# A change to a kernel

A Trainium2 kernel in raw Bass. Each change is traced through the code before it is run; then its result is given, and at the end why.

## The inputs

From the reference program:

~~~python
kernel_name = 'mk_decoder_postln_d1_seqx_r4_c0ace6'
~~~

The reference program's inputs, by name, type and shape:

~~~text
x: float32 [4, 512, 256]
ctx_512: float32 [4, 1024, 128]
L0_attn_Wq: float32 [256, 1024]
L0_attn_Wk: float32 [256, 1024]
L0_attn_Wv: float32 [256, 1024]
L0_attn_Wo: float32 [1024, 256]
L0_attn_bo: float32 [256]
L0_xattn_Wk: float32 [256, 256]
L0_xattn_bk: float32 [256]
L0_xattn_Wq: float32 [256, 256]
L0_xattn_bq: float32 [256]
L0_xattn_Wv: float32 [256, 256]
L0_xattn_bv: float32 [256]
L0_xattn_Wck: float32 [128, 256]
L0_xattn_bck: float32 [256]
L0_xattn_Wcq: float32 [256, 256]
L0_xattn_bcq: float32 [256]
L0_xattn_Wcv: float32 [128, 256]
L0_xattn_bcv: float32 [256]
L0_xattn_Wp: float32 [256, 256]
L0_xattn_bp: float32 [256]
L0_ffn_w1: float32 [1024, 256]
L0_ffn_conv_w: float32 [1024, 1, 3]
L0_ffn_conv_b: float32 [1024]
L0_ffn_w2: float32 [256, 1024]
~~~

## The kernel

This version passes the check below. Parts that the changes do not touch are left out, as marked.

~~~python
from contextlib import ExitStack
import concourse.bass as bass
from concourse import mybir
ALU = mybir.AluOpType
ACT = mybir.ActivationFunctionType
AX = mybir.AxisListType
F32 = mybir.dt.float32
F32R = mybir.dt.float32r
BF16 = mybir.dt.bfloat16
F16 = mybir.dt.float16
P = 128
B, S, D = 4, 512, 256
CTX, CD = 1024, 128
H = 16
TT = S // P
KT = D // P
BANK = 512
HID = 1024
HC = HID // P
GRP = 4
ROUND = 12582912.0
EPS = 1e-5
NEG = -1.0e30
class Signal:
    def __init__(self, sem, per_batch, ahead=0):
        self.sem, self.per_batch, self.ahead = sem, per_batch, ahead
    def wait(self, eng, b, n):
        eng.wait_ge(self.sem, b * self.per_batch + (self.ahead + n))
class Attention:
    def __init__(self, name, dh, keys, causal, lag, ring, by_vector, sem):
        self.name, self.dh, self.keys, self.causal = name, dh, keys, causal
        self.lag, self.ring = lag, ring
        self.scale = dh ** -0.5
        self.wide = dh == 64
        self.kt = keys // P
        self.rows = 2 * dh if self.wide else 3 * dh
        self.vcols = 3 * dh + 1
        self.ocols = dh + 1 if self.wide else 3 * dh + 1
        if causal:
            self.units = [[(0, 0)], [(1, 0), (3, 384)], [(2, 0)]]
            self.widths = [512, 512, 256]
            self.row_units = [[(3, 0, 0), (2, 1, 0), (0, 1, 384)], [(1, 2, 0)]]
            self.row_at = {0: 0, 1: 1}
            self.max_at = 0
            self.neg_at = 0
            self.out_at = 2
        else:
            self.units = [[(j, 0)] for j in range(self.kt)]
            self.widths = [512] * self.kt
            self.row_units = [[(i, 2 * (i % 2), 0)] for i in range(TT)]
            self.row_at = {0: 0, 2: 1, 4: 2, 6: 3}
            self.max_at = 5
            self.neg_at = 5
            self.out_at = 4
        self.U, self.R = len(self.units), len(self.row_units)
        self.by_vector = by_vector
        self.nv = len(by_vector)
        self.np = self.U - self.nv
        self.loads = 7 if self.wide else 3
        U, R = self.U, self.R
        self.loaded = [Signal(sem(f"{name}_loaded{s}"), 4 * 16 * self.loads) for s in range(GRP)]
        self.max_rows = [Signal(sem(f"{name}_max_rows{s}"), 4 * 32) for s in range(GRP)]
        self.row_ready = Signal(sem(f"{name}_row_ready"), H * R)
        self.row_read = Signal(sem(f"{name}_row_read"), H * R, 2)
        self.maxed = Signal(sem(f"{name}_maxed"), H)
        self.max_turned = Signal(sem(f"{name}_max_turned"), H)
        self.negated = Signal(sem(f"{name}_negated"), H)
        self.scored = Signal(sem(f"{name}_scored"), H * U)
        self.exped = Signal(sem(f"{name}_exped"), H * U, 2)
        self.split_v = Signal(sem(f"{name}_split_v"), H * self.nv)
        self.split_p = Signal(sem(f"{name}_split_p"), H * self.np)
        self.summed = Signal(sem(f"{name}_summed"), H * U, ring)
        self.stored = Signal(sem(f"{name}_stored"), H, 2)
    def blocks(self, u):
        out = []
        for j, c in self.units[u]:
            for qt in range(j if self.causal else 0, TT):
                out.append((j, qt, c + (qt - (j if self.causal else 0)) * P))
        return out
def owners(units, who):
    count, out = {}, []
    for n in range(units):
        w = who(n)
        count[w] = count.get(w, 0) + 1
        out.append((w, count[w]))
    return out
def decoder_layer(nc, a, out):
    ctx = ExitStack()
    with ctx:
        def sb(name, shape, dt, scope=ctx):
            return scope.enter_context(nc.sbuf_tensor(name, shape, dt))
        def sem(name):
            return ctx.enter_context(nc.semaphore(name))
        def sig(name, per_batch, ahead=0):
            return Signal(sem(name), per_batch, ahead)
# ... lines 96 to 105 left out
        rows = sb("bias_rows", [P, 4, D], F32)
# ... lines 107 to 122 left out
        osum = sb("osum", [P, 2, TT, 16], F32)
        p_self = sb("p_self", [P, 4, BANK], F32)
        pl_self = sb("pl_self", [P, 4, BANK], F16)
        ks2 = sb("ks2", [P, GRP, S], F32R)
        arena = ExitStack()
        qh, ql, kh, kl = (sb(n, [P, 8, S], F32R, arena) for n in ("qh", "ql", "kh", "kl"))
        arena.close()
        arena = ExitStack()
        y1t = sb("y1t", [P, 8, S], F32, arena)
        arena.close()
        arena = ExitStack()
# ... lines 134 to 138 left out
        stage = sb("stage", [P, 4, 2, S], F32R, arena)
# ... lines 140 to 143 left out
        arena = ExitStack()
# ... lines 145 to 157 left out
        arena = ExitStack()
# ... lines 159 to 173 left out
        v64 = sb("v64", [P, H, TT, 193], BF16, vroom)
# ... lines 175 to 181 left out
        sroom = ExitStack()
        wq, wk, wv = (sb(n, [P, KT, H * 64], F32, sroom) for n in ("wq", "wk", "wv"))
        sroom.close()
        sroom = ExitStack()
        qs1, ks1, qs2 = (sb(n, [P, GRP, S], F32R, sroom) for n in ("qs1", "ks1", "qs2"))
        sroom.close()
        sroom = ExitStack()
        qsd = sb("qsd", [64, GRP, S], F32R, sroom)
        ksd = sb("ksd", [64, GRP, CTX], F32R, sroom)
        sroom.close()
        s_held = sb("s_held", [P, 6 * 1024], F32)
        del s_held
        vs64 = sb("vs64", [P, GRP, TT, 193], BF16)
        vs64_room = vs64
# ... lines 196 to 199 left out
        vs16 = sb("vs16", [P, GRP, CTX // P, 49], BF16, yroom)
        yroom.close()
        y1 = sb("y1", [P, TT, H * 64], F32)
        ps = ctx.enter_context(nc.psum_tensor("ps", [P, 4, BANK], F32))
        ps_s = ctx.enter_context(nc.psum_tensor("ps_s", [P, 2, BANK], F32))
        ps_o = ctx.enter_context(nc.psum_tensor("ps_o", [P, 2, BANK], F32))
        scratch = {n: nc.dram_tensor(f"{n}_stack", (H, 48, c), F32).ap()
                   for n, c in (("q", S), ("k", S), ("cq", S), ("ck", CTX))}
        wide = Attention("wide", 64, S, True, 2, 4, (0,), sem)
        near = Attention("near", 16, S, True, 2, 4, (0,), sem)
        cross = Attention("cross", 16, CTX, False, 4, 8, (1, 4, 7), sem)
        wide.v_src, near.v_src, cross.v_src = v64, v16, vc16
# ... lines 212 to 225 left out
        st_out = [sig(f"st_out{s}", 48 * (3 if s < 2 else 2), 48) for s in range(4)]
# ... lines 227 to 235 left out
        hq_done, out_done = sig("hq_done", 2), sig("out_done", 1)
        block = ctx.enter_context(nc.Block())
        everyone = (wide, near, cross)
        def stacks(k):
            return (qs1, ks1) if k.wide else (qsd, ksd)
        def vslots(k):
            return vs64 if k.wide else vs16
        def probs(k):
            return (p_cross, pl_cross) if k is cross else (p_self, pl_self)
        def ysum(k):
            return y1 if k.wide else (y2 if k is near else y3)
        def upper(t):
            return t.bitcast(BF16).rearrange("p (n two) -> p n two", two=2)[:, :, 1]
        def groups(eng, b, body):
            with eng.Fori(0, H // GRP - 1) as g:
                body(g, eng.snap(b * (H // GRP) + g), False)
            body(H // GRP - 1, eng.snap(b * (H // GRP) + (H // GRP - 1)), True)
        def v_dst(m, part):
            t = vc16 if m < 4 else v16
            at = 2 * (m if m < 4 else m - 4)
            return t[:, :, at:at + 2, 16 * part:16 * part + 16].rearrange("p h t d -> p t h d")
        def v_view(m):
            return vrest[:, m % 2, :].rearrange("p (t h d) -> p t h d", t=2, d=16)
        @block.sync
        def _(eng):
# ... lines 261 to 269 left out
            assert len(setup) == SETUP_LOADS
            for dst, src in setup:
                eng.dma_start(dst, src, allow_slow_non_contiguous=True).then_inc(i_loads, 16)
            def load_group(k, i, g_at, v_at):
                s = i % GRP
                dst = k.loaded[s].sem
                if k.wide:
                    half = slice(64 * (i % 2), 64 * (i % 2) + 64)
                    c = g_at * 2 + i // 2
                    at = bass.ds(c, 1)
                    for to, frm in ((qs1[0:64, s, :], qh), (qs1[64:128, s, :], ql), (qs2[0:64, s, :], qh),
                                    (ks1[0:64, s, :], kh), (ks1[64:128, s, :], kh), (ks2[0:64, s, :], kl)):
                        eng.dma_start(to.bitcast(F32).unsqueeze(1), frm[half, at, :].bitcast(F32)).then_inc(dst, 16)
                else:
                    at = bass.ds(g_at * GRP + i, 1)
                    qn, kn = ("q", "k") if k is near else ("cq", "ck")
                    eng.dma_start(qsd[0:48, s, :].bitcast(F32),
                                  scratch[qn][at].rearrange("a r n -> (a r) n")).then_inc(dst, 16)
                    eng.dma_start(ksd[0:48, s, 0:k.keys].bitcast(F32),
                                  scratch[kn][at].rearrange("a r n -> (a r) n")).then_inc(dst, 16)
                at = bass.ds(g_at * GRP + i, 1)
                eng.dma_start(vslots(k)[:, s, 0:k.kt, :].unsqueeze(1), k.v_src[:, at, :, :]).then_inc(dst, 16)
            def max_row(k, i):
                s = i % GRP
                q, r = (qs2, 64) if k.wide else (qsd, 48)
                for part in range(2):
                    eng.dma_start(q[r + part:r + part + 1, s, :].bitcast(F32).rearrange("o (a n) -> o a n", a=TT),
                                  nm[:, s, part, :].bitcast(F32)).then_inc(k.max_rows[s].sem, 16)
            def attend(k, b):
                for i in range(GRP):
                    load_group(k, i, 0, 0)
                k.negated.wait(eng, b, 1)
                max_row(k, 0)
                def body(g, n, last):
                    neg = [eng.snap(n * GRP + (i + 2)) for i in range(GRP)]
                    done = [eng.snap(n * (GRP * k.U) + (k.ring + (i + 1) * k.U)) for i in range(GRP)]
                    for i in range(GRP):
                        if not last or i < GRP - 1:
                            eng.wait_ge(k.negated.sem, neg[i])
                            max_row(k, i + 1)
                        if not last:
                            eng.wait_ge(k.summed.sem, done[i])
                            eng.nop()
                            load_group(k, i + GRP, g, g)
                groups(eng, b, body)
            with eng.Fori(0, B) as b:
                eng.wait_ge(cross.summed.sem, eng.snap(b * cross.summed.per_batch + cross.ring))
# ... lines 317 to 328 left out
                eng.nop()
                eng.wait_ge(p1_dve.sem, lo)
                eng.nop()
                attend(wide, b)
                sm = eng.snap(b * wide.summed.per_batch + (wide.ring + H * wide.U))
                eng.wait_ge(wide.summed.sem, sm)
                for n, name in (("wxck", "L0_xattn_Wck"), ("wxcv", "L0_xattn_Wcv")):
                    eng.dma_start(wx[n][:], a[name]).then_inc(wx_in.sem, 16)
# ... lines 337 to 340 left out
                for n, (which, c, half) in enumerate(STAGED):
                    s = n % 4
                    eng.wait_ge(st_lo.sem, los[n])
                    parts = (0, 1, 0) if which in ("q", "cq") else (0, 0, 1)
                    for r, part in enumerate(parts):
                        eng.dma_start(scratch[which][8 * c:8 * c + 8, 16 * r:16 * r + 16, half * S:half * S + S],
                                      stage[:, s, part, :].bitcast(F32)).then_inc(st_out[s].sem, 16)
                outs = [eng.snap(b * st_out[s].per_batch + st_out[s].ahead + st_out[s].per_batch) for s in range(4)]
                ucs = eng.snap(b * u_c.per_batch + (u_c.ahead + 6))
                for s in range(4):
                    eng.wait_ge(st_out[s].sem, outs[s])
                    eng.nop()
                eng.wait_ge(u_c.sem, ucs)
                eng.nop()
                attend(near, b)
                sm = eng.snap(b * near.summed.per_batch + (near.ring + H * near.U))
                eng.wait_ge(near.summed.sem, sm)
                eng.nop()
                attend(cross, b)
            eng.wait_ge(y_out.sem, y_out.ahead + B * 16)
        @block.tensor
        def _(eng):
            eng.wait_ge(i_sums, 2)
            eng.wait_ge(i_consts, CONSTS)
            eng.matmul(ps[:, 0, 0:2], ones[:, :], wsum[:, :], start=True, stop=True).then_inc(i_total, 1)
            for n in range(8):
                if n == 0:
# ... lines 368 to 381 left out
            def free(b, own, n, act, dve):
                if n >= 4:
                    who, count = own[n - 4]
                    (act if who == "act" else dve).wait(eng, b, count)
            def turn(bank, src, n=4):
                for j in range(n):
                    mm = eng.transpose(bank[:, j * P:(j + 1) * P], src(j), ident[:, :])
                return mm
            def attend(k, b):
                q, kk = stacks(k)
                vs = vslots(k)
                pr, pl = probs(k)
                U, R = k.U, k.R
                def row_unit(n, i, r):
                    if r == 0:
                        eng.wait_ge(k.loaded[i % GRP].sem, (n + (i // GRP + 1)) * (16 * k.loads))
                    eng.wait_ge(k.row_read.sem, n * (GRP * R) + (i * R + r - 1 + k.row_read.ahead))
                    s = i % GRP
                    for qt, bank, c in k.row_units[r]:
                        spans = [(0, P * (qt + 1))] if k.causal else [(0, BANK), (BANK, BANK)]
                        for x, (k0, w) in enumerate(spans):
                            mm = eng.matmul(ps[:, bank + x, c:c + w], q[0:k.rows, s, qt * P:(qt + 1) * P],
                                            kk[0:k.rows, s, k0:k0 + w], start=True, stop=True)
                        if k.causal:
                            mm = eng.matmul(ps[:, bank, c + qt * P:c + (qt + 1) * P], identb[:, :], mask_q[:, :],
                                            start=False, stop=True, skip_group_check=True)
                    mm.then_inc(k.row_ready.sem, 1)
                def turn_max(n, i):
                    eng.wait_ge(k.maxed.sem, n * GRP + (i + 1))
                    if k.causal:
                        dst = ps[0:TT, 3, 0:P]
                    else:
                        eng.wait_ge(k.stored.sem, n * GRP + (i - 1 + k.stored.ahead))
                        dst = ps_o[0:TT, i % 2, 384:384 + P]
                    eng.transpose(dst, mx[:, i % GRP, :], ident[:, :]).then_inc(k.max_turned.sem, 1)
                def score(n, i, u):
                    if u == 0:
                        eng.wait_ge(k.max_rows[i].sem, (n + 1) * 32)
                    eng.wait_ge(k.exped.sem, n * (GRP * U) + (i * U + u - 1 + k.exped.ahead))
                    bank = (i * U + u) % 2
                    for j, c in k.units[u]:
                        q0 = j * P if k.causal else 0
                        w = S - q0
                        dst = ps_s[:, bank, c:c + w]
                        if k.wide:
                            eng.matmul(dst, ks1[:, i, j * P:(j + 1) * P], qs1[:, i, q0:S], start=True, stop=False)
                            mm = eng.matmul(dst, ks2[0:66, i, j * P:(j + 1) * P], qs2[0:66, i, q0:S],
                                            start=False, stop=True)
                        else:
                            mm = eng.matmul(dst, ksd[0:50, i, j * P:(j + 1) * P], qsd[0:50, i, q0:S],
                                            start=True, stop=True)
                        if k.causal:
                            mm = eng.matmul(ps_s[:, bank, c:c + P], identb[:, :], mask_k[:, :],
                                            start=False, stop=True, skip_group_check=True)
                    mm.then_inc(k.scored.sem, 1)
                def weigh(n, i, u):
# ... lines 438 to 440 left out
                    else:
                        at = [x for x in range(U) if x not in k.by_vector].index(u)
                        eng.wait_ge(k.split_p.sem, n * (GRP * k.np) + (i * k.np + at + 1))
                    if u == 0:
                        eng.wait_ge(k.stored.sem, n * GRP + (i - 1 + k.stored.ahead))
# ... lines 446 to 469 left out
                turn_max(n0, 0)
                def body(g, n, last):
                    for t in range(GRP * U + k.lag):
                        i, u = divmod(t, U)
                        if t < GRP * U:
                            score(n, i, u)
                            if u == k.max_at and k.causal and (not last or i < GRP - 1):
                                turn_max(n, i + 1)
                            if u in k.row_at and (not last or i < 2):
                                row_unit(n, i + 2, k.row_at[u])
                        if t >= k.lag:
                            weigh(n, (t - k.lag) // U, (t - k.lag) % U)
                        if t < GRP * U and u == k.max_at and not k.causal and (not last or i < GRP - 1):
                            turn_max(n, i + 1)
# ... lines 484 to 486 left out
            with eng.Fori(0, B) as b:
# ... lines 488 to 511 left out
                for n in range(N2):
                    free(b, own2, n, p2_act, p2_dve)
                    bank = ps[:, n % 4, :]
                    if n < 8:
                        if n == 0:
                            wide.stored.wait(eng, b, H)
                        mm = turn(bank, lambda t, n=n: y1[:, t, n * P:(n + 1) * P])
                    elif n < 10:
# ... lines 520 to 566 left out
                attend(near, b)
                near.stored.wait(eng, b, H)
                attend(cross, b)
                for n in range(N3):
# ... lines 571 to 615 left out
        def _(eng):
# ... lines 617 to 619 left out
            for n in range(8):
# ... lines 621 to 624 left out
                else:
                    dst = w2t[:, 2 * (n - 4):2 * (n - 4) + 2, :].rearrange("p c n -> p (c n)")
                eng.activation(dst, src, ACT.Copy).then_inc(i_kept, 1)
            def attend(k, b):
                pr, _ = probs(k)
                def body(g, n, last):
                    for i in range(GRP):
                        for u in range(k.U):
                            t = i * k.U + u
                            w = k.widths[u]
                            eng.wait_ge(k.scored.sem, n * (GRP * k.U) + (t + 1))
                            eng.wait_ge(k.summed.sem, n * (GRP * k.U) + (t + 1))
                            eng.activation(pr[:, t % k.ring, 0:w], ps_s[:, t % 2, 0:w], ACT.Exp, scale=k.scale)\
                               .then_inc(k.exped.sem, 1)
                groups(eng, b, body)
            def norm_sd(b, n):
                ln_var.wait(eng, b, n)
                eng.activation(sd[:, :], mv[:, :, 1], ACT.Sqrt, bias=eps[:, 0:1]).then_inc(ln_sd.sem, 1)
            with eng.Fori(0, B) as b:
                for n in range(2):
                    p1.wait(eng, b, n + 1)
                    eng.activation(xt[:, n, :], ps[:, n, :], ACT.Copy).then_inc(p1_act.sem, 1)
                def v_mid(v):
                    p1_dve.wait(eng, b, v + 1)
                    t, half = divmod(v, 2)
                    eng.activation(v64[:, 8 * half:8 * half + 8, t, 65:129],
                                   r1[:, v % 2, :].rearrange("p (h d) -> p h d", d=64), ACT.Copy).then_inc(v_b.sem, 1)
                for v in range(8):
                    p1.wait(eng, b, 3 + v)
# ... lines 654 to 660 left out
                for n in range(16):
                    p1.wait(eng, b, 11 + n)
                    c, which = divmod(n, 2)
                    eng.activation((kh if which else qh)[:, c, :], ps[:, (n + 10) % 4, :], ACT.Copy)\
                       .then_inc(qk_hi.sem, 1)
                attend(wide, b)
                for n in (0, 2, 4, 6):
                    p2.wait(eng, b, n + 1)
                    eng.activation(y1t[:, n, :], ps[:, n % 4, :], ACT.Copy).then_inc(p2_act.sem, 1)
                for n in (10, 11):
                    p2.wait(eng, b, n + 1)
                    eng.activation(ct[:, (n - 10) * S:(n - 9) * S], ps[:, n % 4, :], ACT.Copy).then_inc(p2_act.sem, 1)
                def stage_hi(m, n):
                    which, c, half = STAGED[m]
                    p2.wait(eng, b, n + 1)
                    st_out[m % 4].wait(eng, b, 48 * (m // 4))
                    eng.activation(stage[:, m % 4, 0, :], ps[:, n % 4, :], ACT.Identity,
                                   bias=cols[:, COLS[which], c:c + 1]).then_inc(st_hi.sem, 1)
                def v_parts(m):
                    if m < 6:
                        u_f.wait(eng, b, m + 1)
                        eng.activation(v_dst(m, 0), v_view(m), ACT.Copy).then_inc(u_a.sem, 1)
                    if m:
                        u_r.wait(eng, b, m)
                        eng.activation(v_dst(m - 1, 1), v_view(m - 1), ACT.Copy).then_inc(u_b.sem, 1)
                norm_sd(b, 1)
                for m in range(4):
# ... lines 688 to 690 left out
                for n in (20, 21):
                    p2.wait(eng, b, n + 1)
                    eng.activation(xt[:, n - 20, :], ps[:, n % 4, :], ACT.Copy).then_inc(p2_act.sem, 1)
                for m in range(4):
                    stage_hi(4 + m, 22 + m)
# ... lines 696 to 701 left out
                for n in (0, 1):
                    p3.wait(eng, b, n + 1)
                    eng.activation(xt[:, n, :], ps[:, n % 4, :], ACT.Copy).then_inc(p3_act.sem, 1)
                norm_sd(b, 2)
                for n in (4, 5):
# ... lines 707 to 709 left out
                p3.wait(eng, b, 7)
                eng.activation(tokscale[:, :], ps[:, 2, :], ACT.Copy).then_inc(p3_act.sem, 1)
                def silu(c):
                    conved.wait(eng, b, c + 1)
                    eng.activation(ht[:, c, :], conv[:, c % 2, :], ACT.Silu).then_inc(silued.sem, 1)
                    silued.wait(eng, b, c + 1)
                    maxed.wait(eng, b, c - 1)
                    eng.activation(habs[:, c % 2, :], ht[:, c, :], ACT.Abs).then_inc(absed.sem, 1)
# ... lines 718 to 724 left out
                p3.wait(eng, b, 17)
                eng.activation(tokscale[:, :], ps[:, 0, :], ACT.Copy).then_inc(p3_act.sem, 1)
                norm_sd(b, 3)
                out_done.wait(eng, b, 1)
# ... lines 729 to 731 left out
        def _(eng):
            for k in everyone:
                eng.sem_inc(k.row_read.sem, k.row_read.ahead)
                eng.sem_inc(k.stored.sem, k.stored.ahead)
            eng.sem_inc(maxed.sem, maxed.ahead)
            eng.memset(eps[:, :], EPS)
            eng.memset(ks2[64:96, :, :].bitcast(F32), 1.0)
            eng.drain()
            eng.wait_ge(i_loads, 16 * SETUP_LOADS)
            for n, w in enumerate((w1n, w2n)):
                eng.tensor_reduce(wsum[:, n:n + 1], w[:].rearrange("p c n -> p (c n)"), AX.X, ALU.add,
                                  apply_absolute_value=True).then_inc(i_sums, 1)
            eng.wait_ge(i_total, 1)
            eng.tensor_scalar(wscale[:, :], ps[:, 0, 0:2], 1.0 / (HID * D), 1e-5, ALU.mult, ALU.max)
# ... lines 746 to 748 left out
            for n, (w, q) in enumerate(((w1n, w1q), (w2n, w2q))):
# ... lines 750 to 752 left out
                eng.drain()
                eng.tensor_scalar(q[:], w[:], ROUND, None, ALU.subtract).then_inc(i_wq, 1)
            def attend(k, b):
                pr, pl = probs(k)
                U, R = k.U, k.R
                y = ysum(k)
                def row_max(n, i, r):
                    eng.wait_ge(k.row_ready.sem, n * (GRP * R) + (i * R + r + 1))
                    for qt, bank, c in k.row_units[r]:
                        w = P * (qt + 1) if k.causal else CTX
                        src = ps[:, bank:bank + 2, :].rearrange("p a n -> p (a n)") if not k.causal else ps[:, bank, :]
                        op = eng.tensor_reduce(mx[:, i % GRP, qt:qt + 1], src[:, c:c + w], AX.X, ALU.max)
                    op.then_inc(k.row_read.sem, 1)
                    if r == R - 1:
                        eng.drain().then_inc(k.maxed.sem, 1)
                def negate(n, i):
                    eng.wait_ge(k.max_turned.sem, n * GRP + (i + 1))
                    src = ps[0:TT, 3, 0:P] if k.causal else ps_o[0:TT, i % 2, 384:384 + P]
                    s = i % GRP
                    eng.tensor_scalar(nm[:, s, 0, :], src, -1.0, None, ALU.mult)
                    eng.drain()
                    eng.scalar_tensor_tensor(out=nm[:, s, 1, :], in0=src, scalar=-1.0,
                                             in1=nm[:, s, 0, :].bitcast(F32), op0=ALU.mult, op1=ALU.subtract)\
                       .then_inc(k.negated.sem, 1)
                def split(n, i, u):
                    t = i * U + u
                    w = k.widths[u]
                    eng.wait_ge(k.exped.sem, n * (GRP * U) + (t + 1 + k.exped.ahead))
                    s = t % k.ring
                    eng.tensor_tensor(pl[:, s, 0:w], pr[:, s, 0:w], upper(pr[:, s, 0:w]), ALU.subtract)\
                       .then_inc(k.split_v.sem, 1)
                def store(g, n, i):
# ... lines 785 to 789 left out
                                          AX.X, ALU.add)
                    eng.drain()
                    src = o[:, :, 0:64] if k.wide else osum[:, i % 2, :, :]
                    h = g * GRP + i
                    eng.tensor_tensor(y[:, :, bass.ds(h * k.dh, k.dh)], src,
                                      rec[:, i % 2, :].unsqueeze(2).broadcast_to([P, TT, k.dh]), ALU.mult)\
                       .then_inc(k.stored.sem, 1)
# ... lines 797 to 800 left out
                negate(n0, 0)
                def body(g, n, last):
                    for i in range(GRP):
                        for u in range(U):
                            if u == k.neg_at and k.causal and (not last or i < GRP - 1):
                                negate(n, i + 1)
                            if u in k.row_at and (not last or i < 2):
                                row_max(n, i + 2, k.row_at[u])
                            if u in k.by_vector:
                                split(n, i, u)
                            if u == k.out_at and i:
                                store(g, n, i - 1)
                            if u == k.neg_at and not k.causal and (not last or i < GRP - 1):
                                negate(n, i + 1)
                    store(g, n, GRP - 1)
# ... lines 816 to 830 left out
            def scales(src, n, out_scale):
                eng.tensor_scalar(mc[:, :], src, 1e-5, None, ALU.max)
                eng.drain()
                eng.reciprocal(inv[:, :], mc[:, :])
                eng.tensor_scalar(out_scale[:, :], mc[:, :], wscale[:, n:n + 1], 1.0 / 127.0, ALU.mult, ALU.mult)
                eng.drain()
                eng.tensor_scalar(inv[:, :], inv[:, :], 127.0, None, ALU.mult)
                eng.drain()
            with eng.Fori(0, B) as b:
                for v in range(8):
# ... lines 841 to 843 left out
                    eng.tensor_tensor(r1[:, v % 2, :].rearrange("p (h d) -> p h d", d=64),
                                      ps[:, (v + 2) % 4, :].rearrange("p (h d) -> p h d", d=64),
                                      v64[:, 8 * half:8 * half + 8, t, 0:64], ALU.subtract).then_inc(p1_dve.sem, 1)
                for n in range(16):
                    qk_hi.wait(eng, b, n + 1)
                    c, which = divmod(n, 2)
                    hi, lo = (kh, kl) if which else (qh, ql)
                    eng.tensor_tensor(lo[:, c, :], ps[:, (n + 10) % 4, :], hi[:, c, :].bitcast(F32), ALU.subtract)\
                       .then_inc(p1_dve.sem, 1)
                attend(wide, b)
                eng.memset(ksd[32:64, :, :].bitcast(F32), 1.0)
                for n in (1, 3, 5, 7):
                    p2.wait(eng, b, n + 1)
                    eng.tensor_copy(y1t[:, n, :], ps[:, n % 4, :]).then_inc(p2_dve.sem, 1)
                x_bo.wait(eng, b, 1)
                for n in (8, 9):
                    p2.wait(eng, b, n + 1)
                    eng.tensor_tensor(x1[:, 2 * (n - 8):2 * (n - 8) + 2, :],
# ... lines 862 to 865 left out
                def stage_lo(m, n):
                    which, c, half = STAGED[m]
                    st_hi.wait(eng, b, m + 1)
                    eng.scalar_tensor_tensor(out=stage[:, m % 4, 1, :], in0=ps[:, n % 4, :],
                                             scalar=cols[:, COLS[which], c:c + 1],
                                             in1=stage[:, m % 4, 0, :].bitcast(F32), op0=ALU.add,
                                             op1=ALU.subtract).then_inc(p2_dve.sem, 1)
                    eng.drain().then_inc(st_lo.sem, 1)
                def v_rest(m, n):
                    p2.wait(eng, b, n + 1)
                    u_c.wait(eng, b, m - 1)
                    eng.tensor_tensor(vrest[:, m % 2, :].rearrange("p (t d) -> p t d", t=2),
                                      ps[:, n % 4, :].rearrange("p (t d) -> p t d", t=2),
                                      rows[:, 3 if m < 4 else 2, :].unsqueeze(1).broadcast_to([P, 2, D]), ALU.add)\
                       .then_inc(p2_dve.sem, 1)
                    eng.drain().then_inc(u_f.sem, 1)
                    u_a.wait(eng, b, m + 1)
                    eng.tensor_tensor(v_view(m), v_view(m), v_dst(m, 0), ALU.subtract).then_inc(u_r.sem, 1)
                for m in range(4):
                    stage_lo(m, 12 + m)
# ... lines 886 to 916 left out
                eng.drain()
                eng.tensor_scalar(xq[:], tq[:], ROUND, None, ALU.subtract).then_inc(xq_done.sem, 1)
                for t in range(TT):
                    op = eng.tensor_scalar(diag[:, t, :], ident[:, :], d1[:, t:t + 1], None, ALU.mult)
                op.then_inc(diag_done.sem, 1)
                def convolve(c):
                    mid.wait(eng, b, c + 1)
                    for tap, at in ((0, 0), (2, 2)):
                        op = eng.scalar_tensor_tensor(out=conv[:, c % 2, :], in0=hpad[:, c % 3, at:at + S],
                                                      scalar=convw[:, c, tap:tap + 1], in1=conv[:, c % 2, :],
                                                      op0=ALU.mult, op1=ALU.add)
                        if tap == 0:
                            eng.drain()
                    op.then_inc(conved.sem, 1)
                def largest(c):
                    absed.wait(eng, b, c + 1)
                    if c == 0:
                        eng.tensor_copy(hmax[:, :], habs[:, 0, :])
                    else:
                        eng.tensor_tensor(hmax[:, :], hmax[:, :], habs[:, c % 2, :], ALU.max)
                    eng.drain().then_inc(maxed.sem, 1)
# ... lines 938 to 978 left out
        def _(eng):
# ... lines 980 to 995 left out
            def attend(k, b):
                pr, pl = probs(k)
                def body(g, n, last):
                    for i in range(GRP):
                        for u in range(k.U):
                            if u in k.by_vector:
                                continue
                            t = i * k.U + u
                            w = k.widths[u]
                            s = t % k.ring
                            eng.wait_ge(k.exped.sem, n * (GRP * k.U) + (t + 1 + k.exped.ahead))
                            eng.tensor_tensor(pl[:, s, 0:w], pr[:, s, 0:w], upper(pr[:, s, 0:w]), ALU.subtract)\
                               .then_inc(k.split_p.sem, 1)
                groups(eng, b, body)
# ... lines 1010 to 1013 left out
            with eng.Fori(0, B) as b:
                for v in range(8):
                    v_b.wait(eng, b, v + 1)
                    t, half = divmod(v, 2)
                    eng.tensor_tensor(v64[:, 8 * half:8 * half + 8, t, 129:193],
                                      r1[:, v % 2, :].rearrange("p (h d) -> p h d", d=64),
                                      v64[:, 8 * half:8 * half + 8, t, 65:129], ALU.subtract).then_inc(v_c.sem, 1)
                    if v == 0:
                        eng.memset(v64[:, :, :, 64:65], 1.0)
# ... lines 1023 to 1035 left out
SETUP_LOADS = 13
CONSTS = 1
STAGED = [("ck", 0, 0), ("ck", 0, 1), ("ck", 1, 0), ("ck", 1, 1), ("q", 0, 0), ("k", 0, 0), ("q", 1, 0),
          ("k", 1, 0), ("cq", 0, 0), ("cq", 1, 0)]
COLS = {"q": 0, "k": 1, "cq": 2, "ck": 3}
_INS = ['x', 'ctx_512', 'L0_attn_Wq', 'L0_attn_Wk', 'L0_attn_Wv', 'L0_attn_Wo', 'L0_attn_bo', 'L0_xattn_Wk',
# ... lines 1042 to 1044 left out
def kernel(**inputs):
# ... lines 1046 to 1050 left out
    for name in _INS:
        x = np.ascontiguousarray(inputs[name])
        arrays[f"in_{name}"] = x
        aps[name] = nc.dram_tensor(f"in_{name}", x.shape, mybir.dt.from_np(x.dtype), kind="ExternalInput").ap()
    out = nc.dram_tensor("out_y", (B, S, D), F32, kind="ExternalOutput").ap()
# ... lines 1056 to 1059 left out
~~~

## The check

Each version is built for the chip and then run in the instruction-level simulator with its race detector on. The run must end, and the outputs must be finite and agree with the reference within bounds. A version can fail by a data race, a semaphore race, a deadlock, NaN or inf, wrong values, a read of memory that it has not written, or a refusal by the build. The simulator fills memory that was never written with NaN and refuses most reads of bytes that still belong to an earlier tile.

## Change 1, to the kernel above

~~~diff
--- before.py
+++ after.py
@@ -17,10 +17,12 @@
 BANK = 512
 HID = 1024
 HC = HID // P
+KL, QH, QL, KH = range(4)
 GRP = 4
 ROUND = 12582912.0
 EPS = 1e-5
 NEG = -1.0e30
+MAX_ROW = 96
 class Signal:
     def __init__(self, sem, per_batch, ahead=0):
         self.sem, self.per_batch, self.ahead = sem, per_batch, ahead
@@ -33,7 +35,7 @@
         self.scale = dh ** -0.5
         self.wide = dh == 64
         self.kt = keys // P
-        self.rows = 2 * dh if self.wide else 3 * dh
+        self.rows = 2 * dh if self.wide else MAX_ROW
         self.vcols = 3 * dh + 1
         self.ocols = dh + 1 if self.wide else 3 * dh + 1
         if causal:
@@ -56,9 +58,9 @@
         self.by_vector = by_vector
         self.nv = len(by_vector)
         self.np = self.U - self.nv
-        self.loads = 7 if self.wide else 3
+        self.loads = 4 if self.wide else 2
         U, R = self.U, self.R
-        self.loaded = [Signal(sem(f"{name}_loaded{s}"), 4 * 16 * self.loads) for s in range(GRP)]
+        self.loaded = [Signal(sem(f"{name}_loaded{s}"), 4 * 16 * self.loads) for s in range(GRP // 2)]
         self.max_rows = [Signal(sem(f"{name}_max_rows{s}"), 4 * 32) for s in range(GRP)]
         self.row_ready = Signal(sem(f"{name}_row_ready"), H * R)
         self.row_read = Signal(sem(f"{name}_row_read"), H * R, 2)
@@ -123,9 +125,8 @@
         osum = sb("osum", [P, 2, TT, 16], F32)
         p_self = sb("p_self", [P, 4, BANK], F32)
         pl_self = sb("pl_self", [P, 4, BANK], F16)
-        ks2 = sb("ks2", [P, GRP, S], F32R)
         arena = ExitStack()
-        qh, ql, kh, kl = (sb(n, [P, 8, S], F32R, arena) for n in ("qh", "ql", "kh", "kl"))
+        qk = sb("qk", [P, 8, 4, S], F32R, arena)
         arena.close()
         arena = ExitStack()
         y1t = sb("y1t", [P, 8, S], F32, arena)
@@ -183,13 +184,12 @@
         wq, wk, wv = (sb(n, [P, KT, H * 64], F32, sroom) for n in ("wq", "wk", "wv"))
         sroom.close()
         sroom = ExitStack()
-        qs1, ks1, qs2 = (sb(n, [P, GRP, S], F32R, sroom) for n in ("qs1", "ks1", "qs2"))
+        qk1, qk2 = (sb(n, [P, GRP, 2, S], F32R, sroom) for n in ("qk1", "qk2"))
         sroom.close()
         sroom = ExitStack()
-        qsd = sb("qsd", [64, GRP, S], F32R, sroom)
-        ksd = sb("ksd", [64, GRP, CTX], F32R, sroom)
+        qkd = sb("qkd", [P, GRP, S + CTX], F32R, sroom)
         sroom.close()
-        s_held = sb("s_held", [P, 6 * 1024], F32)
+        s_held = sb("s_held", [P, 8 * 1024], F32)
         del s_held
         vs64 = sb("vs64", [P, GRP, TT, 193], BF16)
         vs64_room = vs64
@@ -203,8 +203,8 @@
         ps = ctx.enter_context(nc.psum_tensor("ps", [P, 4, BANK], F32))
         ps_s = ctx.enter_context(nc.psum_tensor("ps_s", [P, 2, BANK], F32))
         ps_o = ctx.enter_context(nc.psum_tensor("ps_o", [P, 2, BANK], F32))
-        scratch = {n: nc.dram_tensor(f"{n}_stack", (H, 48, c), F32).ap()
-                   for n, c in (("q", S), ("k", S), ("cq", S), ("ck", CTX))}
+        near_stack = nc.dram_tensor("near_stack", (H, 48, 2 * S), F32).ap()
+        cross_stack = nc.dram_tensor("cross_stack", (H, 48, S + CTX), F32).ap()
         wide = Attention("wide", 64, S, True, 2, 4, (0,), sem)
         near = Attention("near", 16, S, True, 2, 4, (0,), sem)
         cross = Attention("cross", 16, CTX, False, 4, 8, (1, 4, 7), sem)
@@ -236,8 +236,10 @@
         hq_done, out_done = sig("hq_done", 2), sig("out_done", 1)
         block = ctx.enter_context(nc.Block())
         everyone = (wide, near, cross)
-        def stacks(k):
-            return (qs1, ks1) if k.wide else (qsd, ksd)
+        def q_rows(k, s, rows, lo, hi):
+            return qk1[rows, s, 0, lo:hi] if k.wide else qkd[rows, s, lo:hi]
+        def k_rows(k, s, rows, lo, hi):
+            return qk1[rows, s, 1, lo:hi] if k.wide else qkd[rows, s, S + lo:S + hi]
         def vslots(k):
             return vs64 if k.wide else vs16
         def probs(k):
@@ -270,34 +272,33 @@
             assert len(setup) == SETUP_LOADS
             for dst, src in setup:
                 eng.dma_start(dst, src, allow_slow_non_contiguous=True).then_inc(i_loads, 16)
-            def load_group(k, i, g_at, v_at):
-                s = i % GRP
-                dst = k.loaded[s].sem
+            def load_pair(k, pair, g):
+                done = k.loaded[pair].sem
+                slots = slice(2 * pair, 2 * pair + 2)
                 if k.wide:
-                    half = slice(64 * (i % 2), 64 * (i % 2) + 64)
-                    c = g_at * 2 + i // 2
-                    at = bass.ds(c, 1)
-                    for to, frm in ((qs1[0:64, s, :], qh), (qs1[64:128, s, :], ql), (qs2[0:64, s, :], qh),
-                                    (ks1[0:64, s, :], kh), (ks1[64:128, s, :], kh), (ks2[0:64, s, :], kl)):
-                        eng.dma_start(to.bitcast(F32).unsqueeze(1), frm[half, at, :].bitcast(F32)).then_inc(dst, 16)
+                    half = slice(64 * pair, 64 * pair + 64)
+                    for to, frm in ((qk1[0:64, slots], qk[half, bass.ds(2 * g, 2), QH::2, :]),
+                                    (qk1[64:128, slots], qk[half, bass.ds(2 * g, 2), QL:, :]),
+                                    (qk2[0:64, slots], qk[half, bass.ds(2 * g, 2), KL:QL, :])):
+                        eng.dma_start(to.bitcast(F32), frm.bitcast(F32)).then_inc(done, 16)
+                    heads = v64[:].rearrange("p (a two) t d -> p two a (t d)", two=2)[:, pair, bass.ds(2 * g, 2), :]
+                    eng.dma_start(vs64[:, slots].rearrange("p s t d -> p s (t d)"), heads).then_inc(done, 16)
                 else:
-                    at = bass.ds(g_at * GRP + i, 1)
-                    qn, kn = ("q", "k") if k is near else ("cq", "ck")
-                    eng.dma_start(qsd[0:48, s, :].bitcast(F32),
-                                  scratch[qn][at].rearrange("a r n -> (a r) n")).then_inc(dst, 16)
-                    eng.dma_start(ksd[0:48, s, 0:k.keys].bitcast(F32),
-                                  scratch[kn][at].rearrange("a r n -> (a r) n")).then_inc(dst, 16)
-                at = bass.ds(g_at * GRP + i, 1)
-                eng.dma_start(vslots(k)[:, s, 0:k.kt, :].unsqueeze(1), k.v_src[:, at, :, :]).then_inc(dst, 16)
-            def max_row(k, i):
-                s = i % GRP
-                q, r = (qs2, 64) if k.wide else (qsd, 48)
+                    at = bass.ds(g * GRP + 2 * pair, 2)
+                    stack = near_stack if k is near else cross_stack
+                    eng.dma_start(qkd[0:48, slots, 0:S + k.keys].bitcast(F32),
+                                  stack[at].rearrange("a r n -> r a n")).then_inc(done, 16)
+                    eng.dma_start(vs16[:, slots, 0:k.kt, :].rearrange("p s t d -> p s (t d)"),
+                                  k.v_src[:, at, :, :].rearrange("p s t d -> p s (t d)")).then_inc(done, 16)
+            def max_row(k, s):
                 for part in range(2):
-                    eng.dma_start(q[r + part:r + part + 1, s, :].bitcast(F32).rearrange("o (a n) -> o a n", a=TT),
+                    r = slice(MAX_ROW + part, MAX_ROW + part + 1)
+                    to = qk2[r, s, 1, :] if k.wide else qkd[r, s, 0:S]
+                    eng.dma_start(to.bitcast(F32).rearrange("o (a n) -> o a n", a=TT),
                                   nm[:, s, part, :].bitcast(F32)).then_inc(k.max_rows[s].sem, 16)
             def attend(k, b):
-                for i in range(GRP):
-                    load_group(k, i, 0, 0)
+                for pair in range(2):
+                    load_pair(k, pair, 0)
                 k.negated.wait(eng, b, 1)
                 max_row(k, 0)
                 def body(g, n, last):
@@ -306,11 +307,11 @@
                     for i in range(GRP):
                         if not last or i < GRP - 1:
                             eng.wait_ge(k.negated.sem, neg[i])
-                            max_row(k, i + 1)
-                        if not last:
+                            max_row(k, (i + 1) % GRP)
+                        if not last and i % 2:
                             eng.wait_ge(k.summed.sem, done[i])
                             eng.nop()
-                            load_group(k, i + GRP, g, g)
+                            load_pair(k, i // 2, g + 1)
                 groups(eng, b, body)
             with eng.Fori(0, B) as b:
                 eng.wait_ge(cross.summed.sem, eng.snap(b * cross.summed.per_batch + cross.ring))
@@ -341,10 +342,12 @@
                 for n, (which, c, half) in enumerate(STAGED):
                     s = n % 4
                     eng.wait_ge(st_lo.sem, los[n])
-                    parts = (0, 1, 0) if which in ("q", "cq") else (0, 0, 1)
-                    for r, part in enumerate(parts):
-                        eng.dma_start(scratch[which][8 * c:8 * c + 8, 16 * r:16 * r + 16, half * S:half * S + S],
-                                      stage[:, s, part, :].bitcast(F32)).then_inc(st_out[s].sem, 16)
+                    stack = near_stack if which in ("q", "k") else cross_stack
+                    first = half * S + (S if which in ("k", "ck") else 0)
+                    lo_at = 2 if which in ("q", "cq") else 1
+                    for r in range(3):
+                        eng.dma_start(stack[8 * c:8 * c + 8, 16 * r:16 * r + 16, first:first + S],
+                                      stage[:, s, int(r == lo_at), :].bitcast(F32)).then_inc(st_out[s].sem, 16)
                 outs = [eng.snap(b * st_out[s].per_batch + st_out[s].ahead + st_out[s].per_batch) for s in range(4)]
                 ucs = eng.snap(b * u_c.per_batch + (u_c.ahead + 6))
                 for s in range(4):
@@ -388,20 +391,19 @@
                     mm = eng.transpose(bank[:, j * P:(j + 1) * P], src(j), ident[:, :])
                 return mm
             def attend(k, b):
-                q, kk = stacks(k)
                 vs = vslots(k)
                 pr, pl = probs(k)
                 U, R = k.U, k.R
                 def row_unit(n, i, r):
-                    if r == 0:
-                        eng.wait_ge(k.loaded[i % GRP].sem, (n + (i // GRP + 1)) * (16 * k.loads))
+                    if r == 0 and i % 2 == 0:
+                        eng.wait_ge(k.loaded[i % GRP // 2].sem, (n + (i // GRP + 1)) * (16 * k.loads))
                     eng.wait_ge(k.row_read.sem, n * (GRP * R) + (i * R + r - 1 + k.row_read.ahead))
                     s = i % GRP
                     for qt, bank, c in k.row_units[r]:
                         spans = [(0, P * (qt + 1))] if k.causal else [(0, BANK), (BANK, BANK)]
                         for x, (k0, w) in enumerate(spans):
-                            mm = eng.matmul(ps[:, bank + x, c:c + w], q[0:k.rows, s, qt * P:(qt + 1) * P],
-                                            kk[0:k.rows, s, k0:k0 + w], start=True, stop=True)
+                            mm = eng.matmul(ps[:, bank + x, c:c + w], q_rows(k, s, slice(0, k.rows), qt * P, (qt + 1) * P),
+                                            k_rows(k, s, slice(0, k.rows), k0, k0 + w), start=True, stop=True)
                         if k.causal:
                             mm = eng.matmul(ps[:, bank, c + qt * P:c + (qt + 1) * P], identb[:, :], mask_q[:, :],
                                             start=False, stop=True, skip_group_check=True)
@@ -419,16 +421,18 @@
                         eng.wait_ge(k.max_rows[i].sem, (n + 1) * 32)
                     eng.wait_ge(k.exped.sem, n * (GRP * U) + (i * U + u - 1 + k.exped.ahead))
                     bank = (i * U + u) % 2
+                    rows = slice(0, MAX_ROW + 2)
                     for j, c in k.units[u]:
                         q0 = j * P if k.causal else 0
                         w = S - q0
                         dst = ps_s[:, bank, c:c + w]
                         if k.wide:
-                            eng.matmul(dst, ks1[:, i, j * P:(j + 1) * P], qs1[:, i, q0:S], start=True, stop=False)
-                            mm = eng.matmul(dst, ks2[0:66, i, j * P:(j + 1) * P], qs2[0:66, i, q0:S],
+                            eng.matmul(dst, qk1[:, i, 1, j * P:(j + 1) * P], qk1[:, i, 0, q0:S],
+                                       start=True, stop=False)
+                            mm = eng.matmul(dst, qk2[rows, i, 0, j * P:(j + 1) * P], qk2[rows, i, 1, q0:S],
                                             start=False, stop=True)
                         else:
-                            mm = eng.matmul(dst, ksd[0:50, i, j * P:(j + 1) * P], qsd[0:50, i, q0:S],
+                            mm = eng.matmul(dst, k_rows(k, i, rows, j * P, (j + 1) * P), q_rows(k, i, rows, q0, S),
                                             start=True, stop=True)
                         if k.causal:
                             mm = eng.matmul(ps_s[:, bank, c:c + P], identb[:, :], mask_k[:, :],
@@ -661,7 +665,7 @@
                 for n in range(16):
                     p1.wait(eng, b, 11 + n)
                     c, which = divmod(n, 2)
-                    eng.activation((kh if which else qh)[:, c, :], ps[:, (n + 10) % 4, :], ACT.Copy)\
+                    eng.activation(qk[:, c, KH if which else QH, :], ps[:, (n + 10) % 4, :], ACT.Copy)\
                        .then_inc(qk_hi.sem, 1)
                 attend(wide, b)
                 for n in (0, 2, 4, 6):
@@ -735,7 +739,6 @@
                 eng.sem_inc(k.stored.sem, k.stored.ahead)
             eng.sem_inc(maxed.sem, maxed.ahead)
             eng.memset(eps[:, :], EPS)
-            eng.memset(ks2[64:96, :, :].bitcast(F32), 1.0)
             eng.drain()
             eng.wait_ge(i_loads, 16 * SETUP_LOADS)
             for n, w in enumerate((w1n, w2n)):
@@ -790,7 +793,7 @@
                                           AX.X, ALU.add)
                     eng.drain()
                     src = o[:, :, 0:64] if k.wide else osum[:, i % 2, :, :]
-                    h = g * GRP + i
+                    h = g * GRP + (2 * (i % 2) + i // 2 if k.wide else i)
                     eng.tensor_tensor(y[:, :, bass.ds(h * k.dh, k.dh)], src,
                                       rec[:, i % 2, :].unsqueeze(2).broadcast_to([P, TT, k.dh]), ALU.mult)\
                        .then_inc(k.stored.sem, 1)
@@ -847,14 +850,18 @@
                 for n in range(16):
                     qk_hi.wait(eng, b, n + 1)
                     c, which = divmod(n, 2)
-                    hi, lo = (kh, kl) if which else (qh, ql)
-                    eng.tensor_tensor(lo[:, c, :], ps[:, (n + 10) % 4, :], hi[:, c, :].bitcast(F32), ALU.subtract)\
+                    if n == 14:
+                        eng.memset(qk2[64:96].bitcast(F32), 0.0)
+                        eng.memset(qk2[96:128, :, 0, :].bitcast(F32), 1.0)
+                    eng.tensor_tensor(qk[:, c, KL if which else QL, :], ps[:, (n + 10) % 4, :],
+                                      qk[:, c, KH if which else QH, :].bitcast(F32), ALU.subtract)\
                        .then_inc(p1_dve.sem, 1)
                 attend(wide, b)
-                eng.memset(ksd[32:64, :, :].bitcast(F32), 1.0)
                 for n in (1, 3, 5, 7):
                     p2.wait(eng, b, n + 1)
                     eng.tensor_copy(y1t[:, n, :], ps[:, n % 4, :]).then_inc(p2_dve.sem, 1)
+                eng.memset(qkd[32:96].bitcast(F32), 0.0)
+                eng.memset(qkd[96:128, :, S:S + CTX].bitcast(F32), 1.0)
                 x_bo.wait(eng, b, 1)
                 for n in (8, 9):
                     p2.wait(eng, b, n + 1)
~~~

### Trace

1. Hunks in order.
 - Constants: `KL, QH, QL, KH`, `MAX_ROW = 96`.
 - `rows` becomes 96 for the narrow kinds.
 - `loads` becomes 4 or 2; `loaded` has two semaphores, one per pair of slots.
 - `ks2` is gone; `qh..kl` become `qk [P,8,4,S]`.
 - `qk1`, `qk2` and `qkd` replace the slot buffers; `s_held` grows to 8*1024.
 - DRAM stacks are merged into `near_stack` and `cross_stack`.
 - `q_rows`/`k_rows` replace `stacks`.
 - Sync: `load_pair`, `max_row` to rows 96/97, pair loads at odd `i`, new stack stores.
 - Tensor: `row_unit` waits once per pair; `score` reads 98 rows.
 - Scalar: hi parts go into `qk`. Vector: a memset is removed, head order in `store` changes, memsets of `qk2` and `qkd` are added.

2. Space. `ks2` gave back 4*512*4 = 8192 bytes. `s_held` grows from 24576 to 32768, also 8192. `qk` is 8*4*512*4 = 65536, equal to four tensors of 16384. The net growth is zero. `qk1` is bytes 0..16383 and `qk2` 16384..32767 of the room; `qkd` is 4*1536*4 = 24576.

3. Wide operands. `QH::2` selects QH, KH for rows 0:64 of `qk1`; `QL:` selects QL, KH for rows 64:128; `KL:QL` selects KL, QH for `qk2`. The products are QH·KH + QL·KH + KL·QH, as before. Rows 64:96 are zero on both sides, 96:98 are ones on the key side and max rows on the query side. Values close.

4. Head order. Slot `i = 2*pair + a` takes partition half `pair` of chunk `2g + a`, so head 4g + 2a + pair. V takes `(a two)` at `[pair, 2g+a]`, the same head. `store` uses `2 * (i % 2) + i // 2`: slots 0,1,2,3 give heads 0,2,1,3. This agrees.

5. Does the `qk2` memset at `n == 14` hit weights still in use? `wq` is 0..8191, `wk` 8192..16383, `wv` 16384..24575. `qk2` overlaps only `wv`. `qk_hi` at 15 follows p1 unit 25; the V units are p1 numbers 3 to 10, so `wv` has been read. The last K projection reads `wk`, outside `qk2`. Closed. The following subtractions increment `p1_dve`, which sync waits for before `attend(wide, b)`.

6. Narrow operands. Loads fill rows 0:48, the memset zeros 32:96, and rows 96:128 of the key columns are 1. Near keys lie at S..2S, cross keys at S..S+CTX, both covered. Does the memset of 32:48 race with the loads? Sync waits `st_lo` and `st_out`, which follow DVE drains issued after the memset. Closed. On reading `qk1`/`qk2` bytes underneath: the memset comes after `p2.wait` for unit 8, behind all wide work on TensorE. The memset starts at partition 32 and covers 64 partitions; the Trainium skill does not state a limit on that, so legality there stays a small doubt.

7. Stack stores. For q kinds `lo_at = 2`, giving hi, hi, lo; for k kinds `lo_at = 1`, giving hi, lo, hi. The products are qh·kh, qh·kl, ql·kh: the same three, reordered consistently. Three DMAs per stage entry remain, so the 48 increments hold.

8. Counts on `loaded`. Wide: three copies plus V give 4*16 = 64 per pair load, 4 loads per batch, 256 = `per_batch`. Narrow: 2*16 = 32. `(n + (i // GRP + 1)) * (16 * k.loads)` gives (n+2)*64 for i = 4. `i % GRP // 2` parses as (i % 4) // 2. The counts are right.

9. Can that wait at i = 4 be met in time? Take wide, b = 0, g = 0, n = 0: U = 3, ring 4, lag 2, `row_at = {0: 0, 1: 1}`.
 Sync: at `i = 0` it issues only `max_row(k, 1)`. At `i = 1` it issues `max_row(k, 2)`, then `eng.wait_ge(k.summed.sem, done[i])` with `done[1]` = 0 + (4 + 2*3) = 10, and only then `load_pair(k, 0, 1)`.
 The semaphore starts from its head start of 4: ScalarE waits `summed >= t + 1` with a 4-slot ring, and `summed` is built with `ahead = ring`. So 10 needs six weighs, t' = 0..5.

10. TensorE order in `body`, per t: `score`, `turn_max`, `row_unit`, then `if t >= k.lag: weigh(n, (t - k.lag) // U, ...)`.
 - t = 2: weigh 0; t = 3: weigh 1; t = 4: weigh 2; t = 5: weigh 3. `summed` reaches at most 8.
 - t = 6: i = 2, u = 0. `score(0, 2, 0)` needs `max_rows[2]`, which sync issued before its `summed` wait, so it passes. `turn_max(0, 3)` follows. Then, as `not last` holds, `row_unit(0, 4, 0)`: `r == 0 and i % 2 == 0`, so it waits `loaded[0] >= 128`.
 - `loaded[0]` is 64 from the first load. The second 64 come from `load_pair(k, 0, 1)`, which sync holds until `summed >= 10`.
 - Weigh 4 is issued at the end of t = 6, after this `row_unit`; weigh 5 at t = 7. TensorE is stopped at the wait and reaches neither.

11. Could something else meet either wait? The body of `weigh` is partly left out, but its calls are printed. One `summed` count per unit is fixed by `H * U` per batch and by ScalarE's `t + 1` waits, so no more than 8 is available at t = 6. `loaded[0]` is raised only in `load_pair`; sync's initial loads give one per pair. The cycle is closed: TensorE waits for sync's load, and sync waits for two later TensorE weighs.

12. The earlier form for contrast: slot 0 was reloaded after `done[0]` = 7, three weighs, reached at t = 4, before t = 6. Slot 1 needed weigh 5 at t = 7, before `row_unit(…, 5, 0)` at t = 9. Pairing moved slot 0's reload behind head 1. Cross has the same shape: `row_unit(4, 0)` at t = 16 against weigh 15 at t = 19.

13. Does data go wrong before this point? Head 0 to head 2 of the first group read loaded slots, zeros and ones as traced in steps 3 to 5. Overlay of `qk` with partly unseen arena buffers is not traced here.

14. Weighing: the wait cycle in the first wide group holds on every schedule and comes before any output. The partition-32 memset is only a possible build objection with no stated rule behind it. The forecast is a hang at TensorE's `loaded[0] >= 128` against sync's `summed >= 10`.

Verdict before the run: it deadlocks (chance of passing: 3 in 100).

### Result

The version was refused by the build.

~~~text
AssertionError: Memset output 0 (qkd) accesses 64 partitions starting at partition 32; an SBUF/PSUM operand of a non-DMA instruction must start at partition 0 (up to 128 partitions), 64 (up to 64) or 32 or 96 (up to 32)
  line 1063, in kernel: decoder_layer(nc, aps, out)
  line 735, in decoder_layer: @block.vector
  line 863, in _: eng.memset(qkd[32:96].bitcast(F32), 0.0)
~~~

## Trying a fix

The build refuses `eng.memset(qkd[32:96].bitcast(F32), 0.0)`: partitions 32 to 95 are 64, but a start at 32 allows at most 32. Step 6 held this only as a doubt. The added line set it off; two memsets, from 32 and from 64, write the same zeros. The other added memsets start at 64 or 96 and cover 32.

Behind it lies the cycle of steps 9 to 11. `load_pair(k, 0, 1)` needs weighs 0 to 5, but `row_unit(0, 4, 0)` stops TensorE at t = 6, before weigh 4. Cross stops at t = 16, before weigh 15 at t = 19. The repair must put row units behind head 1's last weigh. Moving them keeps the paired loads; reloading single slots would undo them.

~~~diff
--- before.py
+++ after.py
@@ -43,5 +43,5 @@
             self.widths = [512, 512, 256]
             self.row_units = [[(3, 0, 0), (2, 1, 0), (0, 1, 384)], [(1, 2, 0)]]
-            self.row_at = {0: 0, 1: 1}
+            self.row_at = {1: 0, 2: 1}
             self.max_at = 0
             self.neg_at = 0
@@ -51,5 +51,5 @@
             self.widths = [512] * self.kt
             self.row_units = [[(i, 2 * (i % 2), 0)] for i in range(TT)]
-            self.row_at = {0: 0, 2: 1, 4: 2, 6: 3}
+            self.row_at = {3: 0, 4: 1, 5: 2, 6: 3}
             self.max_at = 5
             self.neg_at = 5
@@ -480,8 +480,8 @@
                             if u == k.max_at and k.causal and (not last or i < GRP - 1):
                                 turn_max(n, i + 1)
-                            if u in k.row_at and (not last or i < 2):
-                                row_unit(n, i + 2, k.row_at[u])
                         if t >= k.lag:
                             weigh(n, (t - k.lag) // U, (t - k.lag) % U)
+                        if t < GRP * U and u in k.row_at and (not last or i < 2):
+                            row_unit(n, i + 2, k.row_at[u])
                         if t < GRP * U and u == k.max_at and not k.causal and (not last or i < GRP - 1):
                             turn_max(n, i + 1)
@@ -861,5 +861,6 @@
                     p2.wait(eng, b, n + 1)
                     eng.tensor_copy(y1t[:, n, :], ps[:, n % 4, :]).then_inc(p2_dve.sem, 1)
-                eng.memset(qkd[32:96].bitcast(F32), 0.0)
+                eng.memset(qkd[32:64].bitcast(F32), 0.0)
+                eng.memset(qkd[64:96].bitcast(F32), 0.0)
                 eng.memset(qkd[96:128, :, S:S + CTX].bitcast(F32), 1.0)
                 x_bo.wait(eng, b, 1)
~~~

Both zero memsets now have legal spans. The causal kinds issue weigh 5 at t = 7 before `row_unit(0, 4, 0)`; cross issues weigh 15 at t = 19 before it. VectorE follows the same `row_at`, and its splits, stores and negations still precede the TensorE waits that need them. Semaphore counts and space are unchanged. The remaining risk is the `qk` overlay against left-out arena buffers, or a further build refusal; a pass is likelier than not. Chance of passing: 77 in 100.

The patched version passed the check.

The run confirms the patched version as a whole for the check, not on a chip; no run tested the memset split or the row unit order alone. The split cures the refusal and the new order opens the traced wait cycle. Paired loads stay. The price is lookahead: the row units that `body` issues come later, each behind the weigh of its step where that step has one, at `u` 1 and 2 in causal kinds and 3 to 6 in cross. The word "must" in the try is too strong: a pair's queries and keys could also be reloaded behind head 1's last score, with a semaphore of their own, ahead of its values. No run tried that.

## Why change 1 failed

The printed message gives the deciding rule: for a non-DMA operand, the start partition limits how many partitions it may cover. The kernel before the change kept within it, since its memset of `ksd[32:64]` stopped at the bound.

The second fault's rule is that an engine must not wait, ahead of its own later instruction, for something that depends on that instruction. Before the change each slot was reloaded after its own head, so the wait could be met.

On a chip. The build refuses this version, so no program exists and nothing reaches a chip.

The trace in hindsight. Step 6 went wrong. It described the memset as one that "starts at partition 32 and covers 64 partitions", then left legality as "a small doubt". Step 14 ranked it below a hang, although a build refusal is met before any run. The printed code gave a hint but not the rule: the old memsets at `ksd[32:64]` and `ks2[64:96]` each covered 32 partitions, and the change widened the one that starts at 32. Step 1 is incomplete here: it names one removed memset, while the diff removes two, and the one on `ksd[32:64]` was the line to compare.

The wait cycle of steps 9 to 11 recounts correctly on the printed lines, but the refusal came first, so no run showed it. That count, and the try's, rest on one `summed` increment per `weigh`; the increment itself stands in left-out lines, and the `H * U` per batch and ScalarE's `t + 1` waits show it.

To carry over. When a change widens or moves the partition slice of a compute instruction such as a memset, check start and count together: 0 allows 128, 64 allows 64, 32 or 96 allow 32. A build refusal ranks ahead of a hang found by tracing.
